# A change to a kernel

A Trainium2 kernel in Tile for eight cores. Each change is traced through the code before it is run; then its result is given, and at the end why.

## The kernel

This version passes the check below. Parts that the changes do not touch are left out, as marked.

~~~python
import math
import ml_dtypes
import numpy as np
import concourse.bass as bass
from concourse import mybir
AF = mybir.ActivationFunctionType
ALU = mybir.AluOpType
AX = mybir.AxisListType
BF = mybir.dt.bfloat16
F32 = mybir.dt.float32
I32 = mybir.dt.int32
RG = [list(range(8))]
EPS = 1e-5
SAFE = 60.0
def input_shard_spec():
    return {}
def kernel(tc, ins, outs):
    nc = tc.nc
    out = outs[0]
    PE, ACT, DVE, POOL, SP = (mybir.EngineType.PE, mybir.EngineType.Activation, mybir.EngineType.DVE,
                              mybir.EngineType.Pool, mybir.EngineType.SP)
    eye = np.eye(128, dtype=np.float32)
    hmask = np.kron(np.eye(8), np.ones((16, 16))).astype(np.float32)
    one0 = np.zeros((128, 128), np.float32)
    one0[0, :] = 1.0
    cb = np.concatenate([eye, np.ones((128, 128), np.float32), one0, hmask], axis=1)
    cbf_d = nc.inline_tensor(cb.astype(ml_dtypes.bfloat16), name="cbf")
    gmask = np.kron(np.eye(16), np.full((8, 8), 1.0 / 8)).astype(np.float32)
    hm4 = np.kron(np.eye(4), np.ones((32, 1))).astype(np.float32)
    cfm = np.concatenate([gmask, hm4, np.full((128, 2), -0.5, np.float32), np.full((128, 1), EPS, np.float32),
                          np.full((128, 9), math.e, np.float32)], axis=1)
    cf_d = nc.inline_tensor(cfm, name="cf32")
    esel = np.zeros((128, 2, 128), np.float32)
    for e in range(8):
        esel[32 * (e % 4) + e, e // 4, :] = 1.0 / 128
    esel_d = nc.inline_tensor(esel.reshape(128, 256).astype(ml_dtypes.bfloat16), name="esel")
    with (
        tc.sbuf_pool(name="const", bufs=1) as cp,
        tc.sbuf_pool(name="work", bufs=2) as wp,
        tc.psum_pool(name="psT", bufs=4) as psT,
        tc.psum_pool(name="psM", bufs=4) as psM,
    ):
        def mm_tile(shape, dt=F32):
            return psM.tile(shape, dt, name="mm", tag="mm")
        def bank(shape):
            return psT.tile(shape, F32, name="t", tag="t")
        def nosync(a, b):
            tc.add_manual_dep(a.ins, b.ins.name,
                              mybir.DependencyInfo(mybir.DependencyClass.NoSync, mybir.DependencyReason.DATA),
                              reason="engine order")
        x_sb = [cp.tile([128, 1024], BF, name=f"x{b}") for b in range(2)]
        xv = ins["x"][:].rearrange("b c h w -> b c (h w)")
        nc.sync.dma_start(out=x_sb[0][:], in_=xv[0])
        cbf = cp.tile([128, 512], BF, name="cbf_sb")
        nc.scalar.dma_start(out=cbf[:, 0:128], in_=cbf_d[:, 0:128])
        qkvw = cp.tile([128, 3, 128], BF, name="qkvw")
        nc.scalar.dma_start(out=qkvw[:], in_=ins["L0_conv_qkv_weight"][:].rearrange("(t p) c -> p t c", p=128))
        nc.scalar.preload_act_table_set("natural_log_exp_and_others")
        ident, onesb, one0b = cbf[:, 0:128], cbf[:, 128:256], cbf[:, 256:384]
        hmask3 = cbf[:, 384:512].rearrange("p (h v) -> p h v", h=8)
        rows = cp.tile([32, 128], BF, name="rows")
        nc.gpsimd.memset(rows[:], 0.0)
        row0 = cp.tile([128, 2, 128], BF, name="row0")
        nc.gpsimd.memset(row0[:], 0.0)
        cf = cp.tile([128, 144], F32, name="cf_sb")
        nc.sync.dma_start(out=cf[:], in_=cf_d[:])
        gmaskf, hm4f, mhalf, epst, etile = cf[:, 0:128], cf[:, 128:132], cf[:, 132:134], cf[:, 134:135], cf[:, 135:143]
        for i, n in enumerate(["L0_conv_gn_weight", "L0_conv_gn_bias"]):
            nc.sync.dma_start(out=rows[i : i + 1, :], in_=ins[n][:].unsqueeze(0))
        nc.sync.dma_start(out=x_sb[1][:], in_=xv[1])
        nc.sync.dma_start(out=cbf[:, 128:512], in_=cbf_d[:, 128:512])
        pid = nc.gpsimd.partition_id()
        rows2 = cp.tile([32, 128], BF, name="rows2")
        nc.gpsimd.memset(rows2[:], 0.0)
        wsm = cp.tile([128, 5, 128], BF, name="wsm")
        for i, n in enumerate(["L0_conv_out_weight", "L1_attn_Wk", "L1_attn_Wq", "L1_attn_Wv", "L1_attn_Wr"]):
            nc.sync.dma_start(out=wsm[:, i, :], in_=ins[n][:])
        nc.sync.dma_start(out=rows2[8:16, :], in_=ins["L1_ffn_ln_g"][:])
        nc.sync.dma_start(out=rows2[16:24, :], in_=ins["L1_ffn_ln_b"][:])
        w1_sb = cp.tile([128, 8, 512], BF, name="w1_sb")
        w2_sb = cp.tile([128, 8, 512], BF, name="w2_sb")
        for hf in range(2):
            nc.sync.dma_start(out=w1_sb[:, 4 * hf : 4 * hf + 4, :],
                              in_=ins["L1_ffn_W1"][4 * hf : 4 * hf + 4].rearrange("e d h -> d e h"))
        for hf in range(2):
            nc.sync.dma_start(out=w2_sb[:, 4 * hf : 4 * hf + 4, :].rearrange("p e (hc d) -> p e hc d", hc=4),
                              in_=ins["L1_ffn_W2"][4 * hf : 4 * hf + 4].rearrange("e (p hc) d -> p e hc d", hc=4))
        xo = cp.tile([128, 2, 128], BF, name="xo")
        def own(b):
            nc.gpsimd.tensor_copy(
                out=xo[:, b, :].unsqueeze(2),
                in_=x_sb[b][:].rearrange("p (d j) -> p d j", j=8)[:, :, bass.ds(pid, 1)])
        own(0)
        nc.gpsimd.dma_start(out=row0[0:1, 0, :], in_=ins["L0_conv_out_bias"][:].unsqueeze(0))
        own(1)
        nc.gpsimd.dma_start(out=row0[0:1, 1, :], in_=ins["L1_attn_bq"][:].unsqueeze(0))
        for i, n in enumerate(["L1_attn_br", "L1_attn_bv"]):
            nc.gpsimd.dma_start(out=rows2[i : i + 1, :], in_=ins[n][:].unsqueeze(0))
        esl = cp.tile([128, 2, 128], BF, name="esl")
        nc.gpsimd.dma_start(out=esl[:].rearrange("p e t -> p (e t)"), in_=esel_d[:])
        b1_sb = cp.tile([128, 512], BF, name="b1_sb")
        for g in range(4):
            nc.gpsimd.dma_start(out=b1_sb[32 * g : 32 * g + 8, :], in_=ins["L1_ffn_b1"][:])
        wr_sb = cp.tile([128, 8], BF, name="wr_sb")
        nc.gpsimd.dma_start(out=wr_sb[:], in_=ins["L1_ffn_Wr"][:])
        fbr = cp.tile([128, 8], BF, name="fbr")
        nc.gpsimd.dma_start(out=fbr[:], in_=ins["L1_ffn_br"][:].unsqueeze(0).broadcast_to([128, 8]))
        b2_sb = cp.tile([8, 128], BF, name="b2_sb")
        nc.gpsimd.dma_start(out=b2_sb[:], in_=ins["L1_ffn_b2"][:])
        ez = [cp.tile([128, 4, 2, 48], BF, name=f"ez{b}") for b in range(2)]
        va = [cp.tile([128, 8, 17], BF, name=f"va{b}") for b in range(2)]
        for b in range(2):
            nc.gpsimd.memset(ez[b][:], 0.0)
            nc.gpsimd.memset(va[b][:, :, 16:17], 1.0)
        identf = cp.tile([128, 128], F32, name="identf")
        nc.gpsimd.tensor_copy(out=identf[:], in_=ident)
        wrf = cp.tile([128, 8], F32, name="wrf")
        nc.gpsimd.tensor_copy(out=wrf[:], in_=wr_sb[:])
        wqkvT = cp.tile([128, 3, 128], BF, name="wqkvT")
        cols = cp.tile([128, 32], F32, name="cols")
        gbb = cp.tile([128, 1], BF, name="gbb")
        beta = cp.tile([128, 2], F32, name="beta")
        def s_w1():
            pt = mm_tile([128, 3, 128], BF)
            for t in range(3):
                nc.tensor.transpose(pt[:, t, :], qkvw[:, t, :], ident)
            nc.scalar.activation(
                out=wqkvT[:].rearrange("c t (n i) -> c n t i", n=4),
                in_=pt[:].rearrange("c t p -> c (t p)").rearrange("c (n t i) -> c n t i", n=4, t=3),
                func=AF.Copy)
            yield
            pt = mm_tile([128, 32], BF)
            nc.tensor.transpose(pt[:], rows[:], ident[0:32, 0:32])
            nc.vector.tensor_copy(out=cols[:], in_=pt[:])
            nc.vector.tensor_copy(out=gbb[:], in_=cols[:, 1:2])
            yield
            pt = mm_tile([128, 2])
            nc.tensor.matmul(pt[:, 0:1], lhsT=wqkvT[:, 0, :], rhs=gbb[:], start=True, stop=True)
            nc.tensor.matmul(pt[:, 1:2], lhsT=wqkvT[:, 2, :], rhs=gbb[:], start=True, stop=True)
            nc.vector.tensor_copy(out=beta[:], in_=pt[:])
            yield
        INV = 1.0 / math.sqrt(128.0)
        K, V, Q, XN, FLAG, ON, T1, PKQ, ALLP, QT, R2 = ([None, None] for _ in range(11))
        PT = [cp.tile([128, 8, 4, 128], BF, name=f"pT{b}") for b in range(2)]
        def s_gn(b):
            st = wp.tile([128, 2, 6], F32, name="gst")
            mv = wp.tile([128, 2], F32, name="gmv")
            nc.vector.bn_stats(st[:, 0, :], x_sb[b][:, 0:512])
            if b == 1:
                yield
            nc.vector.bn_stats(st[:, 1, :], x_sb[b][:, 512:1024])
            nc.vector.bn_aggr(mv[:], st[:])
            nc.vector.scalar_tensor_tensor(out=mv[:, 1:2], in0=mv[:, 0:1], scalar=mv[:, 0:1], in1=mv[:, 1:2],
                                           op0=ALU.mult, op1=ALU.add)
            yield
            pg = mm_tile([128, 2])
            nc.tensor.matmul(pg[:], lhsT=gmaskf, rhs=mv[:], start=True, stop=True)
            yield
            gs = wp.tile([128, 4], F32, name="gs")
            nc.vector.tensor_copy(out=gs[:, 0:2], in_=pg[:])
            nc.vector.scalar_tensor_tensor(out=gs[:, 2:3], in0=gs[:, 0:1], scalar=gs[:, 0:1], in1=gs[:, 1:2],
                                           op0=ALU.mult, op1=ALU.subtract)
            if b == 0:
                nc.scalar.activation(out=gs[:, 3:4], in_=gs[:, 2:3], func=AF.Ln, scale=-1.0, bias=epst)
                nc.scalar.activation(out=gs[:, 3:4], in_=gs[:, 3:4], func=AF.Exp, scale=-0.5)
            else:
                nc.gpsimd.tensor_scalar(out=gs[:, 3:4], in0=gs[:, 2:3], scalar1=-1.0, scalar2=EPS, op0=ALU.mult, op1=ALU.add)
                nc.gpsimd.tensor_tensor(out=gs[:, 3:4], in0=gs[:, 3:4], in1=mhalf[:, 0:1], op=ALU.pow)
            yield
            nc.vector.tensor_mul(out=gs[:, 3:4], in0=gs[:, 3:4], in1=cols[:, 0:1])
            xno = wp.tile([128, 128], BF, name="xno")
            xn = wp.tile([128, 1024], BF, name="xn")
            q = wp.tile([128, 128], BF, name="q")
            k = wp.tile([128, 1024], BF, name="k")
            v = wp.tile([128, 8, 4, 33], BF, name="v")
            nc.gpsimd.memset(v[:, :, :, 32:33], 1.0)
            K[b], V[b], Q[b], XN[b] = k, v, q, xn
            ps = []
            for o, i, w in ((xn[:, 0:512], x_sb[b][:, 0:512], 1), (xno[:], xo[:, b, :], 0), (xn[:, 512:1024], x_sb[b][:, 512:1024], 1)):
                nc.vector.tensor_scalar(out=o, in0=i, scalar1=gs[:, 0:1], scalar2=gs[:, 3:4], op0=ALU.subtract, op1=ALU.mult)
                p = mm_tile([128, 512 if w else 128])
                nc.tensor.matmul(p[:], lhsT=wqkvT[:, w, :], rhs=o, start=True, stop=True)
                ps.append(p)
            nc.scalar.activation(out=k[:, 0:512], in_=ps[0][:], func=AF.Copy)
            nc.vector.tensor_scalar(out=q[:], in0=ps[1][:], scalar1=beta[:, 0:1], scalar2=INV, op0=ALU.add, op1=ALU.mult)
            if b == 0:
                nc.scalar.activation(out=k[:, 512:1024], in_=ps[2][:], func=AF.Copy)
            else:
                nc.vector.tensor_copy(out=k[:, 512:1024], in_=ps[2][:])
            yield
        def s_v(b):
            xn, v = XN[b], V[b]
            for i in range(2):
                pv = mm_tile([128, 4, 128])
                for t in range(4):
                    kt = 4 * i + t
                    nc.tensor.matmul(pv[:, t, :], lhsT=xn[:, 128 * kt : 128 * kt + 128], rhs=wqkvT[:, 2, :],
                                     start=True, stop=True)
                o, a = v[:, 4 * i : 4 * i + 4, :, 0:32], pv[:].rearrange("p t (h d) -> p t h d", h=4)
                if b == 0 and i == 0:
                    nc.scalar.activation(out=o, in_=a, func=AF.Copy)
                else:
                    nc.vector.tensor_copy(out=o, in_=a)
                yield
        def s_flag(b):
            mq = wp.tile([128, 3], F32, name="mq")
            nc.vector.tensor_reduce(out=mq[:, 1:2], in_=K[b][:, 0:512], axis=AX.X, op=ALU.max, apply_absolute_value=True)
            yield
            nc.vector.tensor_reduce(out=mq[:, 2:3], in_=K[b][:, 512:1024], axis=AX.X, op=ALU.max, apply_absolute_value=True)
            nc.vector.tensor_reduce(out=mq[:, 0:1], in_=Q[b][:], axis=AX.X, op=ALU.max, apply_absolute_value=True)
            nc.vector.tensor_tensor(out=mq[:, 1:2], in0=mq[:, 1:2], in1=mq[:, 2:3], op=ALU.max)
            mp = wp.tile([128, 1], F32, name="mp")
            nc.vector.tensor_mul(out=mp[:], in0=mq[:, 0:1], in1=mq[:, 1:2])
            yield
            pf = mm_tile([1, 4])
            nc.tensor.matmul(pf[:], lhsT=mp[:], rhs=hm4f, start=True, stop=True)
            yield
            mx = wp.tile([1, 1], F32, name="mx")
            nc.vector.tensor_reduce(out=mx[:], in_=pf[:], axis=AX.X, op=ALU.max)
            fl = cp.tile([1, 1], I32, name=f"fl{b}")
            nc.vector.tensor_scalar(out=fl[:], in0=mx[:], scalar1=SAFE, scalar2=None, op0=ALU.is_gt)
            FLAG[b] = fl
            yield
        def s_t(b):
            k, q = K[b], Q[b]
            for i in range(2):
                for pr in range(2):
                    ts = [bank([128, 4, 128]) for _ in range(2)]
                    for j in range(4):
                        kt = 4 * i + j
                        for hh in range(2):
                            h = 2 * pr + hh
                            nc.tensor.matmul(ts[hh][:, j, :], lhsT=k[32 * h : 32 * h + 32, 128 * kt : 128 * kt + 128],
                                             rhs=q[32 * h : 32 * h + 32, :], start=True, stop=True)
                    for hh in range(2):
                        nc.scalar.activation(out=PT[b][:, 4 * i : 4 * i + 4, 2 * pr + hh, :], in_=ts[hh][:], func=AF.Exp)
                    yield
        def pv_mm(po, pt_sb, v, h, kts):
            for kt in kts:
                nc.tensor.matmul(po[:, h, :], lhsT=pt_sb[:, kt, h, :], rhs=v[:, kt, h, :],
                                 start=(kt == 0 and h == 0), stop=(kt == 7 and h == 3))
        def normalise(po, on):
            rc = wp.tile([128, 4], F32, name="rc")
            nc.vector.reciprocal(rc[:].unsqueeze(2), po[:, :, 32:33])
            nc.vector.tensor_tensor(out=on[:], in0=po[:, :, 0:32], in1=rc[:].unsqueeze(2).broadcast_to([128, 4, 32]), op=ALU.mult)
        def s_pv(b):
            po = mm_tile([128, 4, 33])
            for i in range(2):
                for h in range(4):
                    pv_mm(po, PT[b], V[b], h, range(4 * i, 4 * i + 4))
                yield
            on = wp.tile([128, 4, 32], BF, name="on")
            normalise(po, on)
            ON[b] = on
            yield
            fl = nc.values_load(FLAG[b][:], engines=(PE, ACT, DVE))
            with tc.If(fl > 0):
                attn_safe(b, on)
            yield
        def attn_safe(b, on):
            k, v, q = K[b], V[b], Q[b]
            mpad = wp.tile([128, 4, 32], BF, name="mpad", bufs=1)
            nc.vector.memset(mpad[:], 0.0)
            mh = wp.tile([128, 4, 2], F32, name="mh", bufs=1)
            for h in range(4):
                for i in range(2):
                    s = mm_tile([128, 512])
                    nc.tensor.matmul(s[:], lhsT=q[32 * h : 32 * h + 32, :], rhs=k[32 * h : 32 * h + 32, 512 * i : 512 * i + 512],
                                     start=True, stop=True)
                    nc.vector.tensor_reduce(out=mh[:, h, i : i + 1], in_=s[:], axis=AX.X, op=ALU.max, negate=True)
            nc.vector.tensor_tensor(out=mpad[:, :, 0:1], in0=mh[:, :, 0:1], in1=mh[:, :, 1:2], op=ALU.min)
            pm = mm_tile([128, 128], BF)
            nc.tensor.transpose(pm[:], mpad[:].rearrange("p h i -> p (h i)"), ident)
            mT = wp.tile([128, 128], BF, name="mT", bufs=1)
            nc.vector.tensor_copy(out=mT[:], in_=pm[:])
            pt_sb = wp.tile([128, 8, 4, 128], BF, name="pT2", bufs=1)
            for h in range(4):
                for i in range(2):
                    t = mm_tile([128, 4, 128])
                    nc.tensor.matmul(t[:], lhsT=onesb[32 * h : 32 * h + 1, :],
                                     rhs=mT[32 * h : 32 * h + 1, :].unsqueeze(1).broadcast_to([1, 4, 128]),
                                     start=True, stop=False)
                    for j in range(4):
                        kt = 4 * i + j
                        nc.tensor.matmul(t[:, j, :], lhsT=k[32 * h : 32 * h + 32, 128 * kt : 128 * kt + 128],
                                         rhs=q[32 * h : 32 * h + 32, :], start=False, stop=(j == 3))
                    nc.scalar.activation(out=pt_sb[:, 4 * i : 4 * i + 4, h, :], in_=t[:], func=AF.Exp)
            po = mm_tile([128, 4, 33])
            for h in range(4):
                pv_mm(po, pt_sb, v, h, range(8))
            normalise(po, on)
        def rstd(b, dst, var, act):
            if act:
                nc.scalar.activation(out=dst, in_=var, func=AF.Ln, bias=epst)
                nc.scalar.activation(out=dst, in_=dst, func=AF.Exp, scale=-0.5)
            else:
                nc.vector.tensor_scalar(out=dst, in0=var, scalar1=EPS, scalar2=None, op0=ALU.add)
                nc.gpsimd.tensor_tensor(out=dst, in0=dst, in1=mhalf[:, 0:1], op=ALU.pow)
        wsmT = cp.tile([128, 5, 128], BF, name="wsmT")
        cols2 = cp.tile([128, 32], F32, name="cols2")
        bvb = cp.tile([128, 1], BF, name="bvb")
        dconst = cp.tile([128, 1], F32, name="dconst")
        gd = cp.tile([128, 8], F32, name="gd")
        M = cp.tile([128, 8, 128], BF, name="M")
        wt = cp.tile([128, 8, 512], BF, name="wt")
        woT, wkT, wrT = wsmT[:, 0, :], wsmT[:, 1, :], wsmT[:, 4, :]
        wkqvT = wsmT[:, 1:4, :]
        def s_w2():
            pt = mm_tile([128, 5, 128], BF)
            for t in range(5):
                nc.tensor.transpose(pt[:, t, :], wsm[:, t, :], ident)
            nc.vector.tensor_copy(out=wsmT[:], in_=pt[:])
            yield
            pt = mm_tile([128, 32], BF)
            nc.tensor.transpose(pt[:], rows2[:], ident[0:32, 0:32])
            nc.vector.tensor_copy(out=cols2[:], in_=pt[:])
            nc.vector.tensor_copy(out=bvb[:], in_=cols2[:, 1:2])
            nc.gpsimd.tensor_tensor(out=gd[:], in0=cols2[:, 16:24], in1=cols2[:, 8:16], op=ALU.subtract)
            nc.gpsimd.tensor_scalar(out=gd[:], in0=gd[:], scalar1=1.0 / 128, scalar2=1.0, op0=ALU.mult, op1=ALU.mult)
            for e in range(8):
                nc.gpsimd.tensor_scalar(out=M[:, e, :], in0=ident, scalar1=cols2[:, 8 + e : 9 + e], scalar2=gd[:, e : e + 1],
                                        op0=ALU.mult, op1=ALU.add)
            yield
            pt = mm_tile([128, 1])
            nc.tensor.matmul(pt[:], lhsT=wrT, rhs=bvb[:], start=True, stop=True)
            nc.vector.tensor_add(out=dconst[:], in0=pt[:], in1=cols2[:, 0:1])
            yield
        def s_wf():
            for r in range(2):
                pw = [bank([128, 512]) for _ in range(4)]
                for g in range(4):
                    nc.tensor.matmul(pw[g][:], lhsT=esl[32 * g : 32 * g + 8, r, :], rhs=b1_sb[32 * g : 32 * g + 8, :],
                                     start=True, stop=False)
                yield
                for g in range(4):
                    e = 4 * r + g
                    nc.tensor.matmul(pw[g][:], lhsT=M[:, e, :], rhs=w1_sb[:, e, :], start=False, stop=True)
                    nc.scalar.activation(out=wt[:, e, :], in_=pw[g][:], func=AF.Copy)
                    yield
        def s_chain(b):
# ... lines 341 to 345 left out
            oT = wp.tile([128, 128], BF, name="oT")
# ... lines 347 to 349 left out
            st = wp.tile([128, 6], F32, name="st1")
            nc.vector.bn_stats(st[:], p1[:])
            mv = wp.tile([128, 2], F32, name="mv1")
            nc.vector.bn_aggr(mv[:], st[:])
            rs = wp.tile([128, 1], F32, name="rs1")
            t1 = wp.tile([128, 128], F32, name="t1")
# ... lines 356 to 364 left out
            tn = wp.tile([128, 128], BF, name="tn")
# ... lines 366 to 375 left out
            nm = wp.tile([128, 1], BF, name="nm")
            nc.vector.tensor_reduce(out=nm[:], in_=pkT[:], axis=AX.X, op=ALU.max, negate=True)
            dg = wp.tile([128, 128], BF, name="dg")
            nc.vector.tensor_scalar(out=dg[:], in0=ident, scalar1=nm[:, 0:1], scalar2=None, op0=ALU.mult)
            nc.tensor.matmul(pkq[:, 0, :], lhsT=onesb, rhs=dg[:], start=False, stop=True)
            pay = wp.tile([128, 18], F32, name="pay")
# ... lines 382 to 395 left out
        def xchg(pay):
            allp = wp.tile([128, 8, 18], F32, name="allp")
            with tc.collective(replica_groups=RG, shared_outs=[allp[:]], sems=1) as cc:
                (recv,) = cc.sems
                cc.remote_dma_broadcast_einops(allp[:], pay[:], remote_sem=recv, repeat="R p f -> S p R f")
                cc.wait_inc(recv, 16, acquire=[allp[:]])
            return allp
        def s_q(b):
            pkq = PKQ[b]
            qm = wp.tile([128, 8], F32, name="qm")
            q3 = pkq[:, 1, :].rearrange("p (h c) -> p h c", h=8)
            nc.vector.tensor_reduce(out=qm[:].unsqueeze(2), in_=q3, axis=AX.X, op=ALU.max)
            qe = wp.tile([128, 8, 16], F32, name="qe")
# ... lines 409 to 411 left out
            qs = wp.tile([128, 8], F32, name="qs")
            nc.vector.tensor_reduce(out=qs[:].unsqueeze(2), in_=qe[:], axis=AX.X, op=ALU.add)
            nc.vector.reciprocal(qs[:], qs[:])
            qn = wp.tile([128, 8, 16], BF, name="qn")
# ... lines 416 to 419 left out
            qT = wp.tile([128, 128], BF, name="qT")
# ... lines 421 to 423 left out
        def s_b(b):
            allp, qT, t1 = ALLP[b], QT[b], T1[b]
            nM = wp.tile([128, 1], F32, name="nM")
            nc.vector.tensor_reduce(out=nM[:], in_=allp[:, :, 17], axis=AX.X, op=ALU.min)
            w = wp.tile([128, 8], F32, name="w")
# ... lines 429 to 434 left out
            cw = wp.tile([128, 8, 17], F32, name="cw")
            nc.vector.tensor_tensor(out=cw[:], in0=allp[:, :, 0:17], in1=w[:].unsqueeze(2).broadcast_to([128, 8, 17]), op=ALU.mult)
            cs = wp.tile([128, 17], F32, name="cs")
            nc.vector.tensor_reduce(out=cs[:].unsqueeze(2), in_=cw[:].rearrange("p s v -> p v s"), axis=AX.X, op=ALU.add)
            rz = wp.tile([128, 1], F32, name="rz")
            nc.vector.reciprocal(rz[:], cs[:, 16:17])
            cblk = wp.tile([128, 8, 16], BF, name="cblk")
# ... lines 442 to 446 left out
            a_sb = wp.tile([128, 128], BF, name="a_sb")
# ... lines 448 to 451 left out
            t2 = wp.tile([128, 128], F32, name="t2")
            nc.vector.tensor_add(out=t2[:], in0=po2[:], in1=t1[:])
            st = wp.tile([128, 6], F32, name="st2")
            nc.vector.bn_stats(st[:], t2[:])
            mv = wp.tile([128, 2], F32, name="mv2")
            nc.vector.bn_aggr(mv[:], st[:])
            ve = wp.tile([128, 2], F32, name="ve2")
            nc.vector.tensor_scalar(out=ve[:, 0:1], in0=mv[:, 1:2], scalar1=1.0 + EPS, scalar2=EPS * EPS, op0=ALU.mult, op1=ALU.add)
            nc.vector.tensor_scalar(out=ve[:, 1:2], in0=mv[:, 1:2], scalar1=1.0, scalar2=EPS, op0=ALU.mult, op1=ALU.add)
            sc = wp.tile([128, 2], F32, name="sc2")
# ... lines 462 to 468 left out
            xf = wp.tile([128, 128], BF, name="xf")
# ... lines 470 to 472 left out
            u = wp.tile([128, 128], F32, name="u")
            nc.vector.tensor_scalar(out=u[:], in0=t2[:], scalar1=mv[:, 0:1], scalar2=sc[:, 1:2], op0=ALU.subtract, op1=ALU.mult)
            xT = wp.tile([128, 128], BF, name="xT")
# ... lines 476 to 478 left out
        def s_r(b):
# ... lines 480 to 482 left out
            uT = wp.tile([128, 128], F32, name="uT")
# ... lines 484 to 487 left out
            L = wp.tile([128, 8], F32, name="L")
            nc.vector.tensor_add(out=L[:], in0=pl[:], in1=fbr[:])
            top = wp.tile([128, 8], F32, name="top")
            nc.vector.max(top[:], L[:])
            nb = wp.tile([128, 1], F32, name="nb")
            nc.vector.tensor_scalar(out=nb[:], in0=top[:, 0:1], scalar1=top[:, 1:2], scalar2=-0.5, op0=ALU.add, op1=ALU.mult)
            mk = wp.tile([128, 8], F32, name="mk")
            nc.vector.tensor_scalar(out=mk[:], in0=L[:], scalar1=top[:, 1:2], scalar2=0.5, op0=ALU.is_ge, op1=ALU.mult)
            th = wp.tile([128, 8], F32, name="th")
            nc.scalar.activation(out=th[:], in_=L[:], func=AF.Tanh, bias=nb[:, 0:1])
            yield
            g = wp.tile([128, 8], F32, name="g")
# ... lines 500 to 503 left out
            gT = wp.tile([8, 128], BF, name="gT")
# ... lines 505 to 508 left out
            acc = wp.tile([128, 128], F32, name="acc")
# ... lines 510 to 512 left out
        HB = {}
        def s_up(b):
            xT = R2[b][2]
            for e in range(8):
                ph = bank([128, 4, 128])
                for hc in range(4):
                    nc.tensor.matmul(ph[:, hc, :], lhsT=wt[:, e, :].rearrange("c (p hc) -> c hc p", hc=4)[:, hc, :], rhs=xT[:],
                                     start=True, stop=True)
                hb = wp.tile([128, 4, 128], BF, name="hb", bufs=6)
                nc.scalar.activation(out=hb[:], in_=ph[:], func=AF.Gelu)
                HB[b, e] = hb
                yield
        OB = [None, None]
        def s_dn(b):
            for e in range(8):
# ... lines 528 to 532 left out
                if e < 7:
                    nc.vector.scalar_tensor_tensor(out=acc[:], in0=py[:], scalar=g[:, e : e + 1], in1=acc[:], op0=ALU.mult, op1=ALU.add)
                else:
                    ob = wp.tile([128, 128], BF, name="ob")
                    nc.vector.scalar_tensor_tensor(out=ob[:], in0=py[:], scalar=g[:, e : e + 1], in1=acc[:], op0=ALU.mult, op1=ALU.add)
                    OB[b] = ob
                yield
        def s_out(b):
            pf = mm_tile([128, 128], BF)
            nc.tensor.transpose(pf[:], OB[b][:], ident)
            fin = wp.tile([128, 128], BF, name="fin")
            nc.vector.tensor_copy(out=fin[:], in_=pf[:])
            allx = wp.tile([128, 8, 128], BF, name="allx")
            with tc.collective(replica_groups=RG, shared_outs=[allx[:]], sems=1) as cc:
                (recv,) = cc.sems
                cc.remote_dma_broadcast_einops(allx[:], fin[:], remote_sem=recv, repeat="R p f -> S p R f")
                cc.wait_inc(recv, 16, acquire=[allx[:]])
            yield
            fo = wp.tile([128, 128, 8], BF, name="fo")
            od = out[b].rearrange("c h w -> c (h w)")
            for i in range(2):
                o, a = fo[:, 64 * i : 64 * i + 64, :].rearrange("p d j -> p j d"), allx[:, :, 64 * i : 64 * i + 64]
                if i == 0 or b == 0:
                    nc.vector.tensor_copy(out=o, in_=a)
                else:
                    nc.scalar.activation(out=o, in_=a, func=AF.Copy)
                nc.sync.dma_start(out=od[:, 512 * i : 512 * i + 512], in_=fo[:, 64 * i : 64 * i + 64, :].rearrange("p d j -> p (d j)"))
            yield
        live = {}
        def go(*names):
            for n in names:
                n, _, c = n.partition("*")
                if n not in live:
                    f, a = n.rstrip("01"), n[len(n.rstrip("01")):]
                    live[n] = globals_[f](int(a)) if a else globals_[f]()
                for _ in range(int(c or 1)):
                    next(live[n], None)
        globals_ = dict(gn=s_gn, w=s_w1, v=s_v, fl=s_flag, t=s_t, pv=s_pv, ww=s_w2, wf=s_wf, ch=s_chain, q=s_q, b=s_b,
                        r=s_r, up=s_up, dn=s_dn, out=s_out)
        with tc.manual_schedule(engines={PE, ACT, DVE}):
            go("w", "gn0", "w", "gn0", "w", "gn0", "gn1", "gn0")
            go("v0", "t0", "gn1", "v0", "t0", "gn1", "gn1", "t0", "fl0", "t0", "gn1", "pv0", "fl0", "t1", "ww", "fl0", "fl0", "t1", "ww")
            go("pv0", "pv0", "pv0", "ch0", "ww", "v1", "ch0", "t1", "v1", "ch0", "fl1", "ch0", "fl1*3", "t1", "ch0", "pv1", "q0")
            go("pv1*3", "wf", "ch1", "q0", "ch1", "q0", "wf", "ch1", "wf", "ch1", "wf", "ch1", "wf", "q1", "b0", "wf", "q1", "b0", "q1", "b0", "wf")
            go("b0", "wf", "b0", "wf", "wf", "r0")
            nc.scalar.preload_act_table_set("gelu_and_others")
            go("b1", "up0", "r0", "up0", "b1", "r0", "up0", "r0", "dn0", "b1", "up0", "dn0", "b1", "up0", "dn0", "b1", "up0", "dn0")
            go("up0", "dn0", "r1", "up0", "dn0", "r1", "up1", "dn0", "r1", "up1", "dn0", "r1", "up1")
            go("dn1", "up1", "out0", "dn1", "up1", "dn1", "up1", "dn1", "up1", "dn1", "up1", "dn1", "dn1", "dn1", "out1", "out0", "out1")
            assert all(next(g, None) is None for g in live.values())
~~~

## The check

Each version is built for the chip and then run in the instruction-level simulator with its race detector on. The run must end, and the outputs must be finite and agree with the reference within bounds. A version can fail by a data race, a semaphore race, a deadlock, NaN or inf, wrong values, a read of memory that it has not written, or a refusal by the build. The simulator fills memory that was never written with NaN and refuses most reads of bytes that still belong to an earlier tile. Tile gives a tile its slot at its first write; tiles of one tag take their slots in the order in which the code first writes them, while other ready work may be reordered; a deadlock over slots is found when the kernel is built.

## Change 1, to the kernel above

~~~diff
--- before.py
+++ after.py
@@ -39,6 +39,7 @@
         tc.sbuf_pool(name="work", bufs=2) as wp,
         tc.psum_pool(name="psT", bufs=4) as psT,
         tc.psum_pool(name="psM", bufs=4) as psM,
+        tc.manual_schedule(engines={PE, ACT, DVE, POOL}),
     ):
         def mm_tile(shape, dt=F32):
             return psM.tile(shape, dt, name="mm", tag="mm")
@@ -50,72 +51,73 @@
                               reason="engine order")
         x_sb = [cp.tile([128, 1024], BF, name=f"x{b}") for b in range(2)]
         xv = ins["x"][:].rearrange("b c h w -> b c (h w)")
+        cbf = cp.tile([128, 512], BF, name="cbf_sb")
+        qkvw = cp.tile([128, 3, 128], BF, name="qkvw")
+        rows = cp.tile([32, 128], BF, name="rows")
+        rows2 = cp.tile([32, 128], BF, name="rows2")
+        row0 = cp.tile([128, 2, 128], BF, name="row0")
+        cf = cp.tile([128, 144], F32, name="cf_sb")
+        wsm = cp.tile([128, 5, 128], BF, name="wsm")
+        w1_sb = cp.tile([128, 8, 512], BF, name="w1_sb")
+        w2_sb = cp.tile([128, 8, 512], BF, name="w2_sb")
+        xo = cp.tile([128, 2, 128], BF, name="xo")
+        esl = cp.tile([128, 2, 128], BF, name="esl")
+        b1_sb = cp.tile([128, 512], BF, name="b1_sb")
+        wr_sb = cp.tile([128, 8], BF, name="wr_sb")
+        fbr = cp.tile([128, 8], BF, name="fbr")
+        b2_sb = cp.tile([8, 128], BF, name="b2_sb")
+        ez = [cp.tile([128, 4, 2, 48], BF, name=f"ez{b}") for b in range(2)]
+        va = [cp.tile([128, 8, 17], BF, name=f"va{b}") for b in range(2)]
+        identf = cp.tile([128, 128], F32, name="identf")
+        wrf = cp.tile([128, 8], F32, name="wrf")
+        V = [cp.tile([128, 8, 4, 33], BF, name=f"v{b}") for b in range(2)]
+        ident, onesb, one0b = cbf[:, 0:128], cbf[:, 128:256], cbf[:, 256:384]
+        hmask3 = cbf[:, 384:512].rearrange("p (h v) -> p h v", h=8)
+        gmaskf, hm4f, mhalf, epst, etile = cf[:, 0:128], cf[:, 128:132], cf[:, 132:134], cf[:, 134:135], cf[:, 135:143]
         nc.sync.dma_start(out=x_sb[0][:], in_=xv[0])
-        cbf = cp.tile([128, 512], BF, name="cbf_sb")
         nc.scalar.dma_start(out=cbf[:, 0:128], in_=cbf_d[:, 0:128])
-        qkvw = cp.tile([128, 3, 128], BF, name="qkvw")
         nc.scalar.dma_start(out=qkvw[:], in_=ins["L0_conv_qkv_weight"][:].rearrange("(t p) c -> p t c", p=128))
         nc.scalar.preload_act_table_set("natural_log_exp_and_others")
-        ident, onesb, one0b = cbf[:, 0:128], cbf[:, 128:256], cbf[:, 256:384]
-        hmask3 = cbf[:, 384:512].rearrange("p (h v) -> p h v", h=8)
-        rows = cp.tile([32, 128], BF, name="rows")
-        nc.gpsimd.memset(rows[:], 0.0)
-        row0 = cp.tile([128, 2, 128], BF, name="row0")
-        nc.gpsimd.memset(row0[:], 0.0)
-        cf = cp.tile([128, 144], F32, name="cf_sb")
+        nc.vector.memset(rows[:], 0.0)
+        nc.vector.memset(rows2[:], 0.0)
+        nc.vector.memset(row0[:], 0.0)
         nc.sync.dma_start(out=cf[:], in_=cf_d[:])
-        gmaskf, hm4f, mhalf, epst, etile = cf[:, 0:128], cf[:, 128:132], cf[:, 132:134], cf[:, 134:135], cf[:, 135:143]
         for i, n in enumerate(["L0_conv_gn_weight", "L0_conv_gn_bias"]):
             nc.sync.dma_start(out=rows[i : i + 1, :], in_=ins[n][:].unsqueeze(0))
         nc.sync.dma_start(out=x_sb[1][:], in_=xv[1])
         nc.sync.dma_start(out=cbf[:, 128:512], in_=cbf_d[:, 128:512])
-        pid = nc.gpsimd.partition_id()
-        rows2 = cp.tile([32, 128], BF, name="rows2")
-        nc.gpsimd.memset(rows2[:], 0.0)
-        wsm = cp.tile([128, 5, 128], BF, name="wsm")
         for i, n in enumerate(["L0_conv_out_weight", "L1_attn_Wk", "L1_attn_Wq", "L1_attn_Wv", "L1_attn_Wr"]):
             nc.sync.dma_start(out=wsm[:, i, :], in_=ins[n][:])
         nc.sync.dma_start(out=rows2[8:16, :], in_=ins["L1_ffn_ln_g"][:])
         nc.sync.dma_start(out=rows2[16:24, :], in_=ins["L1_ffn_ln_b"][:])
-        w1_sb = cp.tile([128, 8, 512], BF, name="w1_sb")
-        w2_sb = cp.tile([128, 8, 512], BF, name="w2_sb")
+        nc.sync.dma_start(out=wr_sb[:], in_=ins["L1_ffn_Wr"][:])
+        nc.sync.dma_start(out=fbr[:], in_=ins["L1_ffn_br"][:].unsqueeze(0).broadcast_to([128, 8]))
+        nc.sync.dma_start(out=b2_sb[:], in_=ins["L1_ffn_b2"][:])
         for hf in range(2):
             nc.sync.dma_start(out=w1_sb[:, 4 * hf : 4 * hf + 4, :],
                               in_=ins["L1_ffn_W1"][4 * hf : 4 * hf + 4].rearrange("e d h -> d e h"))
         for hf in range(2):
             nc.sync.dma_start(out=w2_sb[:, 4 * hf : 4 * hf + 4, :].rearrange("p e (hc d) -> p e hc d", hc=4),
                               in_=ins["L1_ffn_W2"][4 * hf : 4 * hf + 4].rearrange("e (p hc) d -> p e hc d", hc=4))
-        xo = cp.tile([128, 2, 128], BF, name="xo")
-        def own(b):
+        pid = nc.gpsimd.partition_id()
+        for i, n in enumerate(["L1_attn_br", "L1_attn_bv"]):
+            nc.gpsimd.dma_start(out=rows2[i : i + 1, :], in_=ins[n][:].unsqueeze(0))
+        nc.gpsimd.dma_start(out=row0[0:1, 0, :], in_=ins["L0_conv_out_bias"][:].unsqueeze(0))
+        nc.gpsimd.dma_start(out=row0[0:1, 1, :], in_=ins["L1_attn_bq"][:].unsqueeze(0))
+        for b in range(2):
             nc.gpsimd.tensor_copy(
                 out=xo[:, b, :].unsqueeze(2),
                 in_=x_sb[b][:].rearrange("p (d j) -> p d j", j=8)[:, :, bass.ds(pid, 1)])
-        own(0)
-        nc.gpsimd.dma_start(out=row0[0:1, 0, :], in_=ins["L0_conv_out_bias"][:].unsqueeze(0))
-        own(1)
-        nc.gpsimd.dma_start(out=row0[0:1, 1, :], in_=ins["L1_attn_bq"][:].unsqueeze(0))
-        for i, n in enumerate(["L1_attn_br", "L1_attn_bv"]):
-            nc.gpsimd.dma_start(out=rows2[i : i + 1, :], in_=ins[n][:].unsqueeze(0))
-        esl = cp.tile([128, 2, 128], BF, name="esl")
-        nc.gpsimd.dma_start(out=esl[:].rearrange("p e t -> p (e t)"), in_=esel_d[:])
-        b1_sb = cp.tile([128, 512], BF, name="b1_sb")
-        for g in range(4):
-            nc.gpsimd.dma_start(out=b1_sb[32 * g : 32 * g + 8, :], in_=ins["L1_ffn_b1"][:])
-        wr_sb = cp.tile([128, 8], BF, name="wr_sb")
-        nc.gpsimd.dma_start(out=wr_sb[:], in_=ins["L1_ffn_Wr"][:])
-        fbr = cp.tile([128, 8], BF, name="fbr")
-        nc.gpsimd.dma_start(out=fbr[:], in_=ins["L1_ffn_br"][:].unsqueeze(0).broadcast_to([128, 8]))
-        b2_sb = cp.tile([8, 128], BF, name="b2_sb")
-        nc.gpsimd.dma_start(out=b2_sb[:], in_=ins["L1_ffn_b2"][:])
-        ez = [cp.tile([128, 4, 2, 48], BF, name=f"ez{b}") for b in range(2)]
-        va = [cp.tile([128, 8, 17], BF, name=f"va{b}") for b in range(2)]
         for b in range(2):
+            nc.gpsimd.memset(V[b][:, :, :, 32:33], 1.0)
             nc.gpsimd.memset(ez[b][:], 0.0)
             nc.gpsimd.memset(va[b][:, :, 16:17], 1.0)
-        identf = cp.tile([128, 128], F32, name="identf")
         nc.gpsimd.tensor_copy(out=identf[:], in_=ident)
-        wrf = cp.tile([128, 8], F32, name="wrf")
-        nc.gpsimd.tensor_copy(out=wrf[:], in_=wr_sb[:])
+        def pool_late():
+            nc.gpsimd.dma_start(out=esl[:].rearrange("p e t -> p (e t)"), in_=esel_d[:])
+            for g in range(4):
+                nc.gpsimd.dma_start(out=b1_sb[32 * g : 32 * g + 8, :], in_=ins["L1_ffn_b1"][:])
+            nc.gpsimd.tensor_copy(out=wrf[:], in_=wr_sb[:])
         wqkvT = cp.tile([128, 3, 128], BF, name="wqkvT")
         cols = cp.tile([128, 32], F32, name="cols")
         gbb = cp.tile([128, 1], BF, name="gbb")
@@ -140,24 +142,31 @@
             nc.vector.tensor_copy(out=beta[:], in_=pt[:])
             yield
         INV = 1.0 / math.sqrt(128.0)
-        K, V, Q, XN, FLAG, ON, T1, PKQ, ALLP, QT, R2 = ([None, None] for _ in range(11))
+        K, Q, XN, FLAG, ON, T1, PKQ, ALLP, QT, R2 = ([None, None] for _ in range(10))
         PT = [cp.tile([128, 8, 4, 128], BF, name=f"pT{b}") for b in range(2)]
         def s_gn(b):
             st = wp.tile([128, 2, 6], F32, name="gst")
             mv = wp.tile([128, 2], F32, name="gmv")
-            nc.vector.bn_stats(st[:, 0, :], x_sb[b][:, 0:512])
-            if b == 1:
-                yield
-            nc.vector.bn_stats(st[:, 1, :], x_sb[b][:, 512:1024])
-            nc.vector.bn_aggr(mv[:], st[:])
+            gs = wp.tile([128, 4], F32, name="gs")
+            half = 1.0
+            for i in range(2 - b):
+                nc.vector.bn_stats(st[:, i, :], x_sb[b][:, 512 * i : 512 * i + 512])
+            nc.vector.bn_aggr(mv[:], st[:, 0 : 2 - b, :])
             nc.vector.scalar_tensor_tensor(out=mv[:, 1:2], in0=mv[:, 0:1], scalar=mv[:, 0:1], in1=mv[:, 1:2],
                                            op0=ALU.mult, op1=ALU.add)
             yield
+            if b == 1:
+                junk = wp.tile([128, 512], BF, name="junk", bufs=1)
+                sm = wp.tile([128, 2], F32, name="gsm")
+                for i, f in enumerate((AF.Copy, AF.Square)):
+                    nc.scalar.activation(out=junk[:], in_=x_sb[b][:, 512:1024], func=f, accum_out=sm[:, i : i + 1])
+                yield
+                nc.vector.scalar_tensor_tensor(out=mv[:], in0=sm[:], scalar=1.0 / 512, in1=mv[:], op0=ALU.mult, op1=ALU.add)
+                half = 0.5
             pg = mm_tile([128, 2])
             nc.tensor.matmul(pg[:], lhsT=gmaskf, rhs=mv[:], start=True, stop=True)
             yield
-            gs = wp.tile([128, 4], F32, name="gs")
-            nc.vector.tensor_copy(out=gs[:, 0:2], in_=pg[:])
+            nc.vector.tensor_scalar(out=gs[:, 0:2], in0=pg[:], scalar1=half, scalar2=None, op0=ALU.mult)
             nc.vector.scalar_tensor_tensor(out=gs[:, 2:3], in0=gs[:, 0:1], scalar=gs[:, 0:1], in1=gs[:, 1:2],
                                            op0=ALU.mult, op1=ALU.subtract)
             if b == 0:
@@ -172,21 +181,24 @@
             xn = wp.tile([128, 1024], BF, name="xn")
             q = wp.tile([128, 128], BF, name="q")
             k = wp.tile([128, 1024], BF, name="k")
-            v = wp.tile([128, 8, 4, 33], BF, name="v")
-            nc.gpsimd.memset(v[:, :, :, 32:33], 1.0)
-            K[b], V[b], Q[b], XN[b] = k, v, q, xn
+            K[b], Q[b], XN[b] = k, q, xn
+            parts = ((xn[:, 0:512], x_sb[b][:, 0:512], 1), (xno[:], xo[:, b, :], 0), (xn[:, 512:1024], x_sb[b][:, 512:1024], 1))
+            for o, i, w in parts:
+                nc.vector.tensor_scalar(out=o, in0=i, scalar1=gs[:, 0:1], scalar2=gs[:, 3:4], op0=ALU.subtract, op1=ALU.mult)
+            if b == 1:
+                yield
             ps = []
-            for o, i, w in ((xn[:, 0:512], x_sb[b][:, 0:512], 1), (xno[:], xo[:, b, :], 0), (xn[:, 512:1024], x_sb[b][:, 512:1024], 1)):
-                nc.vector.tensor_scalar(out=o, in0=i, scalar1=gs[:, 0:1], scalar2=gs[:, 3:4], op0=ALU.subtract, op1=ALU.mult)
+            for o, i, w in parts[:2]:
                 p = mm_tile([128, 512 if w else 128])
                 nc.tensor.matmul(p[:], lhsT=wqkvT[:, w, :], rhs=o, start=True, stop=True)
                 ps.append(p)
             nc.scalar.activation(out=k[:, 0:512], in_=ps[0][:], func=AF.Copy)
             nc.vector.tensor_scalar(out=q[:], in0=ps[1][:], scalar1=beta[:, 0:1], scalar2=INV, op0=ALU.add, op1=ALU.mult)
-            if b == 0:
-                nc.scalar.activation(out=k[:, 512:1024], in_=ps[2][:], func=AF.Copy)
-            else:
-                nc.vector.tensor_copy(out=k[:, 512:1024], in_=ps[2][:])
+            yield
+            p = mm_tile([128, 512])
+            nc.tensor.matmul(p[:], lhsT=wqkvT[:, 1, :], rhs=xn[:, 512:1024], start=True, stop=True)
+            yield
+            nc.vector.tensor_copy(out=k[:, 512:1024], in_=p[:])
             yield
         def s_v(b):
             xn, v = XN[b], V[b]
@@ -196,11 +208,7 @@
                     kt = 4 * i + t
                     nc.tensor.matmul(pv[:, t, :], lhsT=xn[:, 128 * kt : 128 * kt + 128], rhs=wqkvT[:, 2, :],
                                      start=True, stop=True)
-                o, a = v[:, 4 * i : 4 * i + 4, :, 0:32], pv[:].rearrange("p t (h d) -> p t h d", h=4)
-                if b == 0 and i == 0:
-                    nc.scalar.activation(out=o, in_=a, func=AF.Copy)
-                else:
-                    nc.vector.tensor_copy(out=o, in_=a)
+                nc.vector.tensor_copy(out=v[:, 4 * i : 4 * i + 4, :, 0:32], in_=pv[:].rearrange("p t (h d) -> p t h d", h=4))
                 yield
         def s_flag(b):
             mq = wp.tile([128, 3], F32, name="mq")
@@ -254,48 +262,40 @@
             ON[b] = on
             yield
             fl = nc.values_load(FLAG[b][:], engines=(PE, ACT, DVE))
+            sx = mm_tile([128, 512])
             with tc.If(fl > 0):
-                attn_safe(b, on)
-            yield
-        def attn_safe(b, on):
+                attn_safe(b, on, sx)
+            yield
+        def attn_safe(b, on, sx):
             k, v, q = K[b], V[b], Q[b]
-            mpad = wp.tile([128, 4, 32], BF, name="mpad", bufs=1)
+            mpad = wp.tile([128, 4, 32], F32, name="mpad", bufs=1)
             nc.vector.memset(mpad[:], 0.0)
             mh = wp.tile([128, 4, 2], F32, name="mh", bufs=1)
             for h in range(4):
                 for i in range(2):
-                    s = mm_tile([128, 512])
-                    nc.tensor.matmul(s[:], lhsT=q[32 * h : 32 * h + 32, :], rhs=k[32 * h : 32 * h + 32, 512 * i : 512 * i + 512],
+                    nc.tensor.matmul(sx[:], lhsT=q[32 * h : 32 * h + 32, :], rhs=k[32 * h : 32 * h + 32, 512 * i : 512 * i + 512],
                                      start=True, stop=True)
-                    nc.vector.tensor_reduce(out=mh[:, h, i : i + 1], in_=s[:], axis=AX.X, op=ALU.max, negate=True)
+                    nc.vector.tensor_reduce(out=mh[:, h, i : i + 1], in_=sx[:], axis=AX.X, op=ALU.max, negate=True)
             nc.vector.tensor_tensor(out=mpad[:, :, 0:1], in0=mh[:, :, 0:1], in1=mh[:, :, 1:2], op=ALU.min)
-            pm = mm_tile([128, 128], BF)
-            nc.tensor.transpose(pm[:], mpad[:].rearrange("p h i -> p (h i)"), ident)
+            nc.tensor.transpose(sx[:, 0:128], mpad[:].rearrange("p h i -> p (h i)"), identf[:])
             mT = wp.tile([128, 128], BF, name="mT", bufs=1)
-            nc.vector.tensor_copy(out=mT[:], in_=pm[:])
+            nc.vector.tensor_copy(out=mT[:], in_=sx[:, 0:128])
             pt_sb = wp.tile([128, 8, 4, 128], BF, name="pT2", bufs=1)
+            t = sx[:].rearrange("p (j q) -> p j q", j=4)
             for h in range(4):
                 for i in range(2):
-                    t = mm_tile([128, 4, 128])
-                    nc.tensor.matmul(t[:], lhsT=onesb[32 * h : 32 * h + 1, :],
+                    nc.tensor.matmul(t, lhsT=onesb[32 * h : 32 * h + 1, :],
                                      rhs=mT[32 * h : 32 * h + 1, :].unsqueeze(1).broadcast_to([1, 4, 128]),
                                      start=True, stop=False)
                     for j in range(4):
                         kt = 4 * i + j
                         nc.tensor.matmul(t[:, j, :], lhsT=k[32 * h : 32 * h + 32, 128 * kt : 128 * kt + 128],
                                          rhs=q[32 * h : 32 * h + 32, :], start=False, stop=(j == 3))
-                    nc.scalar.activation(out=pt_sb[:, 4 * i : 4 * i + 4, h, :], in_=t[:], func=AF.Exp)
-            po = mm_tile([128, 4, 33])
+                    nc.scalar.activation(out=pt_sb[:, 4 * i : 4 * i + 4, h, :], in_=t, func=AF.Exp)
+            po = sx[:, 0:132].rearrange("p (h d) -> p h d", h=4)
             for h in range(4):
                 pv_mm(po, pt_sb, v, h, range(8))
             normalise(po, on)
-        def rstd(b, dst, var, act):
-            if act:
-                nc.scalar.activation(out=dst, in_=var, func=AF.Ln, bias=epst)
-                nc.scalar.activation(out=dst, in_=dst, func=AF.Exp, scale=-0.5)
-            else:
-                nc.vector.tensor_scalar(out=dst, in0=var, scalar1=EPS, scalar2=None, op0=ALU.add)
-                nc.gpsimd.tensor_tensor(out=dst, in0=dst, in1=mhalf[:, 0:1], op=ALU.pow)
         wsmT = cp.tile([128, 5, 128], BF, name="wsmT")
         cols2 = cp.tile([128, 32], F32, name="cols2")
         bvb = cp.tile([128, 1], BF, name="bvb")
@@ -569,14 +569,14 @@
                     next(live[n], None)
         globals_ = dict(gn=s_gn, w=s_w1, v=s_v, fl=s_flag, t=s_t, pv=s_pv, ww=s_w2, wf=s_wf, ch=s_chain, q=s_q, b=s_b,
                         r=s_r, up=s_up, dn=s_dn, out=s_out)
-        with tc.manual_schedule(engines={PE, ACT, DVE}):
-            go("w", "gn0", "w", "gn0", "w", "gn0", "gn1", "gn0")
-            go("v0", "t0", "gn1", "v0", "t0", "gn1", "gn1", "t0", "fl0", "t0", "gn1", "pv0", "fl0", "t1", "ww", "fl0", "fl0", "t1", "ww")
-            go("pv0", "pv0", "pv0", "ch0", "ww", "v1", "ch0", "t1", "v1", "ch0", "fl1", "ch0", "fl1*3", "t1", "ch0", "pv1", "q0")
-            go("pv1*3", "wf", "ch1", "q0", "ch1", "q0", "wf", "ch1", "wf", "ch1", "wf", "ch1", "wf", "q1", "b0", "wf", "q1", "b0", "q1", "b0", "wf")
-            go("b0", "wf", "b0", "wf", "wf", "r0")
-            nc.scalar.preload_act_table_set("gelu_and_others")
-            go("b1", "up0", "r0", "up0", "b1", "r0", "up0", "r0", "dn0", "b1", "up0", "dn0", "b1", "up0", "dn0", "b1", "up0", "dn0")
-            go("up0", "dn0", "r1", "up0", "dn0", "r1", "up1", "dn0", "r1", "up1", "dn0", "r1", "up1")
-            go("dn1", "up1", "out0", "dn1", "up1", "dn1", "up1", "dn1", "up1", "dn1", "up1", "dn1", "dn1", "dn1", "out1", "out0", "out1")
-            assert all(next(g, None) is None for g in live.values())
+        go("w", "gn0", "w", "gn0", "w", "gn0", "gn1", "gn0", "gn1", "gn0", "gn1", "gn0", "t0", "gn1")
+        pool_late()
+        go("gn0", "t0", "gn1", "v0", "t0", "gn1", "t0", "v0", "pv0", "t1", "fl0", "fl0", "gn1*2", "pv0", "t1", "fl0", "fl0", "pv0", "pv0")
+        go("ww*2", "v1", "ww", "ch0", "v1", "t1", "fl1", "ch0", "t1", "fl1", "ch0", "pv1", "ch0", "fl1*2", "ch0")
+        go("pv1*3", "q0", "wf", "ch1", "q0", "ch1", "q0", "wf", "ch1", "wf", "ch1", "wf", "ch1", "wf", "q1", "b0", "wf", "q1", "b0", "q1", "b0", "wf")
+        go("b0", "wf", "b0", "wf", "wf", "r0")
+        nc.scalar.preload_act_table_set("gelu_and_others")
+        go("b1", "up0", "r0", "up0", "b1", "r0", "up0", "r0", "dn0", "b1", "up0", "dn0", "b1", "up0", "dn0", "b1", "up0", "dn0")
+        go("up0", "dn0", "r1", "up0", "dn0", "r1", "up1", "dn0", "r1", "up1", "dn0", "r1", "up1")
+        go("dn1", "up1", "out0", "dn1", "up1", "dn1", "up1", "dn1", "up1", "dn1", "up1", "dn1", "dn1", "dn1", "out1", "out0", "out1")
+        assert all(next(g, None) is None for g in live.values())
~~~

### Trace

1. The hunks, in order.
   - `tc.manual_schedule(engines={PE, ACT, DVE, POOL})` now covers the whole body. POOL joins and the prologue is included.
   - The const tiles are created early. `V` becomes two `cp` tiles instead of the `wp` tag "v".
   - The memsets of `rows`, `rows2` and `row0` move to DVE. The loads of `wr_sb`, `fbr` and `b2_sb` move to `nc.sync`. `esl`, `b1_sb` and `wrf` move into `pool_late()`.
   - `s_gn`: for b=1, half the statistics come from ACT `accum_out` (tiles `junk`, `gsm`), followed by a factor `half`. The K halves are split over more yields.
   - `s_v`: every evacuation is on DVE.
   - `attn_safe`: one PSUM tile `sx` (tag "mm") replaces about eighteen. `mpad` becomes F32.
   - `rstd` is deleted.
   - The `go` lists are rewritten.

2. Prologue, the first writer of each byte. `rows`, `rows2` and `row0` are fully zeroed by DVE before the row DMAs in program order, so Tile orders each DMA after its memset. `rows2` rows 0-1 come from gpsimd DMAs and rows 8-23 from sync; the rest is zero. `V[b][:, :, :, 32:33]` gets 1.0 from POOL, and columns 0:32 are written by `s_v` for kt 0-3 and 4-7. `identf` copies `ident` after `cbf[:, 0:128]` has been requested. All are traced before their readers.

3. Does a load moved to `nc.sync` need a cast? The Trainium skill states in its DMA page that a casting DMA must be issued from GpSimd. The tiles `wr_sb`, `fbr` and `b2_sb` are BF. Loads already on sync, `x`, `L1_ffn_W1` and `L1_ffn_ln_g`, also land in BF tiles, and the starting kernel passes. The dtypes of these three inputs are not printed, but nothing marks them as different.

4. `pool_late()`: are `esl`, `b1_sb` and `wrf` late for a reader? It runs after the first `go` list. `esl` and `b1_sb` are read in `wf`, first in the fourth list. `wrf` has no printed reader, but router work in `r0` comes much later. It closes by program order.

5. `s_gn(1)` arithmetic. `range(2 - b)` is one trip, so `st[:, 0, :]` is written and `bn_aggr` reads `st[:, 0:1, :]`; the unwritten half is not read. Then `mv` = (m, var + m²) over 512 columns. ACT writes `sm[:, 0]` = Σx and `sm[:, 1]` = Σx². `sm/512 + mv` is twice the mean and twice the second moment over 1024. The group matmul averages 8 rows, and `half = 0.5` restores it. For b=0 both halves are read and `half = 1.0`. `gs[:, 2:3]` = mean² − E2, and both rstd branches negate it. `junk` has one slot, with two writes on ACT in order and no reader.

6. Yield counts. gn0 has segments: stats, pg, gs, two projections, third projection, copy (6). gn1 has 8: stats, ACT sums, pg, gs, xn, two projections, third, copy. The first list runs gn0 six times and gn1 to segment 4. The second runs gn1 5, 6, then `gn1*2` for 7 and 8. Is `t1` too early? Its first call precedes 7 and 8, but with i=0 it reads `k[:, 0:512]` and `q`, both written in segment 6. Its third call, i=1, comes in the third list, after segment 8. `v1` reads `xn` from segment 5. `fl0` gets four calls before the fourth `pv0`, which loads `FLAG[0]`; `fl1` likewise (1, 1, 2) before `pv1*3`.

7. Tag "t", four slots. Each `t` call opens two banks and empties them in the same segment. `t1` ends in the third list. `wf` then opens four banks in call 1 and empties one in each of calls 2-5; call 6 opens four again, and call 10 ends it. No `up0` bank comes before call 10. Count: seven in list four, three in list five.

8. Tag "mm", four slots, where a fifth live tile under manual order would stop the engines. List one: `gn0` segment 5 leaves one tile, `gn1` segment 3 adds pg, so two. List two: `po` from `pv0` stays open across `fl0` and `gn1*2`: `po` plus one p, emptied before pf is made, so two. List three: `po` of `pv1` now spans `ch0` calls 4 and 5, and pf is made between them. Live there: `po`, pf, `pkq`, plus whatever `s_chain` holds over that yield. Its lines are partly left out, so a total cannot be formed. One more tile would make four, which fits; two more would deadlock. The printed lines do not show a fifth.

9. `sx`. Created before `tc.If`, and all its writes and reads lie inside the If. With the branch untaken nothing reads it. Branch taken: a score matmul with `start=True`, a DVE reduce, eight times in turn; each next matmul overwrites what the reduce reads, so Tile orders it by the WAR. The transpose writes F32 into `sx[:, 0:128]` from F32 `mpad` with `identf`, dtypes equal as the PSUM page requires. Then `t` over 512 columns, 2 KiB, one bank: the ones-row matmul has `start=True`, four accumulations follow, then the Exp. Last, `po` on columns 0:132: the first `pv_mm` clears the bank's bits, so h=1..3 overwrite on first touch and accumulate afterwards. No two groups are open at once. The other live mm tile in list four may be `pkq` of batch 0; two fit.

10. POOL in written order. Could a receive wait hold back something that another core's send needs? Every core runs one list, and each send stands before its own wait, with `pay` produced from earlier work. Same-engine dependencies through SBUF, such as `gs[:, 3:4]` written and read by consecutive POOL instructions, stay on the same partitions per core, and Tile supplies the semaphores.

11. `rstd` deleted: no printed line calls it. Parts of `s_chain` and `s_b` are left out; the printed `s_b` lines form `ve` and `sc` themselves. No verdict can rest on an unseen call.

12. Operands: DVE reads one PSUM input in the new `tensor_scalar` from `pg`; POOL touches no PSUM; the `s_v` copies go PSUM to SBUF on DVE. New SBUF is `junk` at 1 KiB plus small tiles, with `V` merely moved.

13. Weighing. Statistics, writers, segment counts and bank "t" all close. The riskiest spot is tag "mm" during `ch0` calls 4 and 5 with `po` open; the printed lines show three live there, and a fourth still fits. A deadlock stays possible through unseen tiles, and a refused name through `rstd`, but neither is shown. The forecast is a pass.

Verdict before the run: it passes the check (chance of passing: 72 in 100).

### Result

The version passed the check.

## Why change 1 passed

A near version deadlocked:

~~~text
concourse.bass_interp.DeadlockException: Deadlock detected!
Tile mm_703 (needed by I-699, BassTileConditionalBlock from kernel.py::265) is waiting for a slot of tag 'mm' (without tag= or offset=, a tile's tag is its name) of pool 'psM' (bufs=4); only 1 of that tag's slots is held (by mm_640), but this control-flow block can't start until as many are free as its body uses.
If the tiles on a line above must be live at the same time, raise bufs= for their tag or give some of them another tag.
Core 0, ins I-826, InstTensorReduce from kernel.py::415 deadlocked waiting for instruction I-699, BassTileConditionalBlock from kernel.py::265 to start in instruction I-826
[cut]
~~~

From that version to this one:

~~~diff
--- before.py
+++ after.py
@@ -263,28 +263,27 @@
             yield
             fl = nc.values_load(FLAG[b][:], engines=(PE, ACT, DVE))
+            sx = mm_tile([128, 512])
             with tc.If(fl > 0):
-                attn_safe(b, on)
-            yield
-        def attn_safe(b, on):
+                attn_safe(b, on, sx)
+            yield
+        def attn_safe(b, on, sx):
             k, v, q = K[b], V[b], Q[b]
-            mpad = wp.tile([128, 4, 32], BF, name="mpad", bufs=1)
+            mpad = wp.tile([128, 4, 32], F32, name="mpad", bufs=1)
             nc.vector.memset(mpad[:], 0.0)
             mh = wp.tile([128, 4, 2], F32, name="mh", bufs=1)
             for h in range(4):
                 for i in range(2):
-                    s = mm_tile([128, 512])
-                    nc.tensor.matmul(s[:], lhsT=q[32 * h : 32 * h + 32, :], rhs=k[32 * h : 32 * h + 32, 512 * i : 512 * i + 512],
+                    nc.tensor.matmul(sx[:], lhsT=q[32 * h : 32 * h + 32, :], rhs=k[32 * h : 32 * h + 32, 512 * i : 512 * i + 512],
                                      start=True, stop=True)
-                    nc.vector.tensor_reduce(out=mh[:, h, i : i + 1], in_=s[:], axis=AX.X, op=ALU.max, negate=True)
+                    nc.vector.tensor_reduce(out=mh[:, h, i : i + 1], in_=sx[:], axis=AX.X, op=ALU.max, negate=True)
             nc.vector.tensor_tensor(out=mpad[:, :, 0:1], in0=mh[:, :, 0:1], in1=mh[:, :, 1:2], op=ALU.min)
-            pm = mm_tile([128, 128], BF)
-            nc.tensor.transpose(pm[:], mpad[:].rearrange("p h i -> p (h i)"), ident)
+            nc.tensor.transpose(sx[:, 0:128], mpad[:].rearrange("p h i -> p (h i)"), identf[:])
             mT = wp.tile([128, 128], BF, name="mT", bufs=1)
-            nc.vector.tensor_copy(out=mT[:], in_=pm[:])
+            nc.vector.tensor_copy(out=mT[:], in_=sx[:, 0:128])
             pt_sb = wp.tile([128, 8, 4, 128], BF, name="pT2", bufs=1)
+            t = sx[:].rearrange("p (j q) -> p j q", j=4)
             for h in range(4):
                 for i in range(2):
-                    t = mm_tile([128, 4, 128])
-                    nc.tensor.matmul(t[:], lhsT=onesb[32 * h : 32 * h + 1, :],
+                    nc.tensor.matmul(t, lhsT=onesb[32 * h : 32 * h + 1, :],
                                      rhs=mT[32 * h : 32 * h + 1, :].unsqueeze(1).broadcast_to([1, 4, 128]),
                                      start=True, stop=False)
@@ -293,16 +292,9 @@
                         nc.tensor.matmul(t[:, j, :], lhsT=k[32 * h : 32 * h + 32, 128 * kt : 128 * kt + 128],
                                          rhs=q[32 * h : 32 * h + 32, :], start=False, stop=(j == 3))
-                    nc.scalar.activation(out=pt_sb[:, 4 * i : 4 * i + 4, h, :], in_=t[:], func=AF.Exp)
-            po = mm_tile([128, 4, 33])
+                    nc.scalar.activation(out=pt_sb[:, 4 * i : 4 * i + 4, h, :], in_=t, func=AF.Exp)
+            po = sx[:, 0:132].rearrange("p (h d) -> p h d", h=4)
             for h in range(4):
                 pv_mm(po, pt_sb, v, h, range(8))
             normalise(po, on)
-        def rstd(b, dst, var, act):
-            if act:
-                nc.scalar.activation(out=dst, in_=var, func=AF.Ln, bias=epst)
-                nc.scalar.activation(out=dst, in_=dst, func=AF.Exp, scale=-0.5)
-            else:
-                nc.vector.tensor_scalar(out=dst, in0=var, scalar1=EPS, scalar2=None, op0=ALU.add)
-                nc.gpsimd.tensor_tensor(out=dst, in0=dst, in1=mhalf[:, 0:1], op=ALU.pow)
         wsmT = cp.tile([128, 5, 128], BF, name="wsmT")
         cols2 = cp.tile([128, 32], F32, name="cols2")
~~~

The fragile place is the fourth segment of `s_pv(1)`, the `tc.If`. The rule comes from the message: a control-flow block cannot start until as many slots of a tag are free as its body uses.

In the near version `attn_safe` makes 18 "mm" tiles in its body (8 `s`, `pm`, 8 `t`, `po`). With `bufs=4` that counts as all four slots, since the message leaves three free and the block still could not start. One slot was held by mm_640, likely batch 0's `pkq`. Its creation in `s_chain` is left out, but `s_q` reduces `pkq[:, 1, :]` on DVE.

The list `go("pv1*3", "q0", ...)` puts that first `q0` segment behind the If on DVE, in manual order. The message gives two links of the cycle: I-826, a TensorReduce at line 415, waits for block I-699, and the block waits for slots while mm_640 holds one. Line 415 is that reduce of `pkq`: it is line 407 of the starting kernel, moved by the same eight lines as the `tc.If` (257 to 265). That mm_640 stays held until this reduce has run is the link that the message leaves out.

The starting kernel also had 18 tiles in the body. It was protected by its order: `"pv1", "q0"` end its third list, so `q0` ran its first segment before the If.

The passing version keeps the later order, but `sx = mm_tile([128, 512])` stands outside `tc.If` and every step in the arm reuses it. The body makes no "mm" tile, so `sx` needs one slot beside the held one. F32 `mpad` and `identf[:]` follow from the transpose into F32 `sx`. The deadlock over slots was found when the near version was built; the safe arm's arithmetic is not known to have been exercised in the run that passed.

On a chip. No chip run of this version is shown, and a pass in the simulator leaves that open.

The trace in hindsight. Step 9 decided it: "The other live mm tile in list four may be `pkq` of batch 0; two fit" names the right pair, one held tile and `sx`. It did not see that a block reserves slots for its body at once, nor that the old 18-tile body would have clashed with the later `q0`. Step 13 ranked the span of `ch0` calls 4 and 5 as riskiest instead.

One detail of step 11 proves false: the printed `s_b` lines form `ve` but only create `sc`, which is filled in left-out lines 462 to 468. Steps 8, 9 and 11 rested on left-out lines. The pass settles the doubts of steps 8 and 11: "mm" fits in four slots through `ch0`, and no unseen line calls `rstd`. Step 3's dtype doubt is settled too: the build accepted the three moved loads.

To carry over. When a manual schedule moves the reader of a live PSUM tile behind a `tc.If`, count the slots the block's body uses against those free at its start. A tile created outside and reused inside keeps that count to one.
